# Moving one node tile from the dense to the edge-pair path in a two-layer graph attention plus expert FFN kernel

A Trainium2 kernel in raw Bass, reviewed for correctness before it was run.

## The reference

~~~python
import numpy as np
import jax
import jax.numpy as jnp
def _softmax(x, axis=-1):
    return jax.nn.softmax(x, axis=axis)
def _gelu(x):
    return jax.nn.gelu(x, approximate=True)
def _silu(x):
    return jax.nn.silu(x)
def _sigmoid(x):
    return jax.nn.sigmoid(x)
def _layernorm(x, axis=-1, eps=1e-05):
    m = jnp.mean(x, axis=axis, keepdims=True)
    v = jnp.var(x, axis=axis, keepdims=True)
    return (x - m) / jnp.sqrt(v + eps)
def _scatter_add(tgt, idx, src, axis=0):
    return tgt.at[idx].add(src)
def _segment_sum(src, seg, n):
    return jax.ops.segment_sum(src, seg, n)
kernel_name = 'mk_gnn_ffn_d1_gnn_r32_6d5f16'
def setup_inputs(seed: int=0):
    np.random.seed(seed)
    _w = jnp.asarray
    def _rec_inputs():
        import jax
        import jax.numpy as jnp
        _gk = jax.random.key(seed)
        x = -8.776e-05 + 1 * jax.random.normal(jax.random.fold_in(_gk, 1), (3125, 256), jnp.float32)
        _s = jax.random.randint(jax.random.fold_in(_gk, 2), (25000,), 0, 3125, jnp.int32)
        _d = jax.random.randint(jax.random.fold_in(_gk, 3), (25000,), 0, 3125, jnp.int32)
        _loop = jnp.arange(3125, dtype=jnp.int32)
        src = jnp.concatenate([_s, _d, _loop])
        dst = jnp.concatenate([_d, _s, _loop])
        _o = jnp.argsort(dst, stable=True)
        src = src[_o]
        dst = dst[_o]
        return (x, src, dst)
    x, src, dst = _rec_inputs()
    def _L0_gnn_setup():
        import jax, jax.numpy as jnp
        import numpy as np
        N = 625
        E = 10000
        D_IN = 256
        HID = 64
        HEADS = 4
        D_OUT = 256
        EPS = 1e-05
        SLOPE = 0.2
        def _gat(x, src, dst, W, a_src, a_dst, b, heads, ch, concat):
            n = x.shape[0]
            h = (x @ W).reshape(n, heads, ch)
            es = (h * a_src).sum(-1)
            ed = (h * a_dst).sum(-1)
            e = jax.nn.leaky_relu(es[src] + ed[dst], SLOPE)
            m = jax.ops.segment_max(e, dst, num_segments=n)
            w = jnp.exp(e - m[dst])
            den = jax.ops.segment_sum(w, dst, num_segments=n)
            alpha = w / den[dst]
            msg = h[src] * alpha[:, :, None]
            out = jax.ops.segment_sum(msg, dst, num_segments=n)
            out = out.reshape(n, heads * ch) if concat else out.mean(axis=1)
            return out + b
        def _layernorm(x, g, b):
            mu = x.mean(-1, keepdims=True)
            v = ((x - mu) ** 2).mean(-1, keepdims=True)
            return (x - mu) * jax.lax.rsqrt(v + EPS) * g + b
        key = jax.random.key(seed)
        ks = jax.random.split(key, 10)
        def glorot(k, shape):
            fan_in, fan_out = (shape[0], int(np.prod(shape[1:])))
            s = np.sqrt(2.0 / (fan_in + fan_out)).astype(np.float32)
            return jax.random.normal(k, shape, dtype=jnp.float32) * s
        x = jax.random.normal(ks[0], (N, D_IN), dtype=jnp.float32)
        edge_index = jax.random.randint(ks[1], (2, E), 0, N, dtype=jnp.int64)
        return {'x': x, 'edge_index': edge_index, 'W1': glorot(ks[2], (D_IN, HEADS * HID)), 'a1_src': glorot(ks[3], (HEADS, HID)), 'a1_dst': glorot(ks[4], (HEADS, HID)), 'b1': jnp.zeros((HEADS * HID,), jnp.float32), 'ln_g': jnp.ones((HEADS * HID,), jnp.float32), 'ln_b': jnp.zeros((HEADS * HID,), jnp.float32), 'W2': glorot(ks[5], (HEADS * HID, D_OUT)), 'a2_src': glorot(ks[6], (1, D_OUT)), 'a2_dst': glorot(ks[7], (1, D_OUT)), 'b2': jnp.zeros((D_OUT,), jnp.float32)}
    _L0_gnn_all = _L0_gnn_setup()
    _L0_gnn_in = {k: v for k, v in _L0_gnn_all.items() if k in ('W1', 'a1_src', 'a1_dst', 'b1', 'ln_g', 'ln_b', 'W2', 'a2_src', 'a2_dst', 'b2')}
    del _L0_gnn_all
    def _L0_ffn_setup():
        import jax, jax.numpy as jnp
        import numpy as np
        TOP_K = 2
        LN_EPS = 1e-05
        key = jax.random.key(seed)
        ks = jax.random.split(key, 8)
        B, S, D, E, H = (16, 1024, 256, 8, 1024)
        x = jax.random.normal(ks[0], (B, S, D), dtype=jnp.float32)
        Wr = jax.random.normal(ks[1], (D, E), dtype=jnp.float32) * 0.1
        br = jnp.zeros((E,), dtype=jnp.float32)
        ln_g = jnp.ones((E, D), dtype=jnp.float32)
        ln_b = jnp.zeros((E, D), dtype=jnp.float32)
        W1 = jax.random.normal(ks[2], (E, D, H), dtype=jnp.float32) * (1.0 / np.sqrt(D))
        b1 = jnp.zeros((E, H), dtype=jnp.float32)
        W2 = jax.random.normal(ks[3], (E, H, D), dtype=jnp.float32) * (1.0 / np.sqrt(H))
        b2 = jnp.zeros((E, D), dtype=jnp.float32)
        return {'x': x, 'Wr': Wr, 'br': br, 'ln_g': ln_g, 'ln_b': ln_b, 'W1': W1, 'b1': b1, 'W2': W2, 'b2': b2}
    _L0_ffn_all = _L0_ffn_setup()
    _L0_ffn_in = {k: v for k, v in _L0_ffn_all.items() if k in ('Wr', 'br', 'ln_g', 'ln_b', 'W1', 'b1', 'W2', 'b2')}
    del _L0_ffn_all
    return {'x': x, 'src': src, 'dst': dst, 'L0_gnn_W1': _L0_gnn_in['W1'], 'L0_gnn_a1_src': _L0_gnn_in['a1_src'], 'L0_gnn_a1_dst': _L0_gnn_in['a1_dst'], 'L0_gnn_b1': _L0_gnn_in['b1'], 'L0_gnn_ln_g': _L0_gnn_in['ln_g'], 'L0_gnn_ln_b': _L0_gnn_in['ln_b'], 'L0_gnn_W2': _L0_gnn_in['W2'], 'L0_gnn_a2_src': _L0_gnn_in['a2_src'], 'L0_gnn_a2_dst': _L0_gnn_in['a2_dst'], 'L0_gnn_b2': _L0_gnn_in['b2'], 'L0_ffn_Wr': _L0_ffn_in['Wr'], 'L0_ffn_br': _L0_ffn_in['br'], 'L0_ffn_ln_g': _L0_ffn_in['ln_g'], 'L0_ffn_ln_b': _L0_ffn_in['ln_b'], 'L0_ffn_W1': _L0_ffn_in['W1'], 'L0_ffn_b1': _L0_ffn_in['b1'], 'L0_ffn_W2': _L0_ffn_in['W2'], 'L0_ffn_b2': _L0_ffn_in['b2']}
def reference(x, src, dst, L0_gnn_W1, L0_gnn_a1_src, L0_gnn_a1_dst, L0_gnn_b1, L0_gnn_ln_g, L0_gnn_ln_b, L0_gnn_W2, L0_gnn_a2_src, L0_gnn_a2_dst, L0_gnn_b2, L0_ffn_Wr, L0_ffn_br, L0_ffn_ln_g, L0_ffn_ln_b, L0_ffn_W1, L0_ffn_b1, L0_ffn_W2, L0_ffn_b2):
    import jax
    import jax.numpy as jnp
    def _L0_gnn_ref(x, edge_index, W1, a1_src, a1_dst, b1, ln_g, ln_b, W2, a2_src, a2_dst, b2):
        import jax, jax.numpy as jnp
        import numpy as np
        N = 625
        E = 10000
        D_IN = 256
        HID = 64
        HEADS = 4
        D_OUT = 256
        EPS = 1e-05
        SLOPE = 0.2
        def _gat(x, src, dst, W, a_src, a_dst, b, heads, ch, concat):
            n = x.shape[0]
            h = (x @ W).reshape(n, heads, ch)
            es = (h * a_src).sum(-1)
            ed = (h * a_dst).sum(-1)
            e = jax.nn.leaky_relu(es[src] + ed[dst], SLOPE)
            m = jax.ops.segment_max(e, dst, num_segments=n)
            w = jnp.exp(e - m[dst])
            den = jax.ops.segment_sum(w, dst, num_segments=n)
            alpha = w / den[dst]
            msg = h[src] * alpha[:, :, None]
            out = jax.ops.segment_sum(msg, dst, num_segments=n)
            out = out.reshape(n, heads * ch) if concat else out.mean(axis=1)
            return out + b
        def _layernorm(x, g, b):
            mu = x.mean(-1, keepdims=True)
            v = ((x - mu) ** 2).mean(-1, keepdims=True)
            return (x - mu) * jax.lax.rsqrt(v + EPS) * g + b
        loops = jnp.arange(N, dtype=edge_index.dtype)
        src = jnp.concatenate([edge_index[0], loops])
        dst = jnp.concatenate([edge_index[1], loops])
        h = _gat(x, src, dst, W1, a1_src, a1_dst, b1, HEADS, HID, True)
        h = jax.nn.relu(_layernorm(h, ln_g, ln_b))
        out = _gat(h, src, dst, W2, a2_src, a2_dst, b2, 1, D_OUT, False)
        return out
    def _L0_ffn_ref(x, Wr, br, ln_g, ln_b, W1, b1, W2, b2):
        import jax, jax.numpy as jnp
        import numpy as np
        TOP_K = 2
        LN_EPS = 1e-05
        B, S, D = x.shape
        N = B * S
        xt = x.reshape(N, D)
        logits = xt @ Wr + br
        probs = jax.nn.softmax(logits, axis=-1)
        top_p, top_idx = jax.lax.top_k(probs, TOP_K)
        weights = top_p / top_p.sum(axis=-1, keepdims=True)
        mu = xt.mean(axis=-1, keepdims=True)
        var = ((xt - mu) ** 2).mean(axis=-1, keepdims=True)
        xn = (xt - mu) * jax.lax.rsqrt(var + LN_EPS)
        xe = xn[None, :, :] * ln_g[:, None, :] + ln_b[:, None, :]
        h = jax.nn.gelu(jnp.einsum('end,edh->enh', xe, W1) + b1[:, None, :], approximate=False)
        y = jnp.einsum('enh,ehd->end', h, W2) + b2[:, None, :]
        y_tok = jnp.transpose(y, (1, 0, 2))
        sel = jnp.take_along_axis(y_tok, top_idx[:, :, None], axis=1)
        out = (weights[:, :, None] * sel).sum(axis=1)
        return out.reshape(B, S, D)
    edge_index = jnp.stack([src, dst])
    x = x + _L0_gnn_ref(_layernorm(x, axis=-1), edge_index, L0_gnn_W1, L0_gnn_a1_src, L0_gnn_a1_dst, L0_gnn_b1, L0_gnn_ln_g, L0_gnn_ln_b, L0_gnn_W2, L0_gnn_a2_src, L0_gnn_a2_dst, L0_gnn_b2)
    x = x + _L0_ffn_ref(_layernorm(x, axis=-1)[None], L0_ffn_Wr, L0_ffn_br, L0_ffn_ln_g, L0_ffn_ln_b, L0_ffn_W1, L0_ffn_b1, L0_ffn_W2, L0_ffn_b2)[0]
    return x
_drawn_inputs = setup_inputs
def setup_inputs(seed=0):
    import zlib
    import numpy as np
    out = dict(_drawn_inputs(seed))
    spreads = {'L0_gnn_b1': (0.0, 0.1),
     'L0_gnn_ln_g': (1.0, 0.2),
     'L0_gnn_ln_b': (0.0, 0.1),
     'L0_gnn_b2': (0.0, 0.1),
     'L0_ffn_br': (0.0, 0.1),
     'L0_ffn_ln_g': (1.0, 0.2),
     'L0_ffn_ln_b': (0.0, 0.1),
     'L0_ffn_b1': (0.0, 0.1),
     'L0_ffn_b2': (0.0, 0.1)}
    factors = {}
    for name, (base, spread) in spreads.items():
        noise = np.random.default_rng([zlib.crc32(name.encode()), seed]).standard_normal(out[name].shape)
        drawn = base * np.exp(spread * noise) if base else spread * noise
        out[name] = jnp.asarray(drawn.astype(out[name].dtype))
    for name, factor in factors.items():
        out[name] = (out[name] * factor).astype(out[name].dtype)
    return out
~~~

## The kernel before

This version passed the check below.

Parts that the change does not touch are left out, as marked.

~~~python
import numpy as np
import concourse.bass as bass
from concourse import mybir
from contextlib import ExitStack
P = 128
N, D = 3125, 256
HEADS, CH = 4, 64
E_IN = 53125
LOOPS = 625
EXPERTS, HID = 8, 1024
SLOPE, EPS = 0.2, 1e-5
NT = (N + P - 1) // P
LAST = N - (NT - 1) * P
NPAD = NT * P
ROWS = (E_IN + P - 1) // P
LOOP_ROWS = (LOOPS + P - 1) // P
EMPTY_ROW = ROWS + LOOP_ROWS
PAD_ROWS = EMPTY_ROW + 1
PAD_DST = 9999
WIN = 16
PER_TILE = P // WIN
NW = (N + WIN - 1) // WIN
NO_DST = NW * WIN
VISITS = 3
RUN = 32
KEYS = NT * WIN
SPAN = 3
WCOLS = NT * PER_TILE
W1T = HEADS * (CH + 1)
T1W = W1T + HEADS
W2T = D + 1
T2W = W2T + 1
GENW = W1T
SPREAD = 60.0
ND = 13
DW = ND * PER_TILE
B1 = ((0, 1),) + tuple((t, min(3, ND - t)) for t in range(1, ND, 3))
B2 = tuple((t, min(2, ND - t)) for t in range(0, ND, 2))
Q1, Q2 = len(B1) * NT, len(B2) * NT
PAIR = 5
PW = 2 * WIN
PAIRS = (NW - DW) // 2
EDGE_TILES = range(ND, NT)
GROUP_N, GROUP_V = (DW, PAIRS), (VISITS, PAIR)
GROUP_R = tuple(n * P // RUN for n in GROUP_V)
PER_STEP = 3
SLOTS1 = 3
SLOTS2 = 8
ROW_SLOTS = (3, 4)
W_AT, W_PAIR = SLOTS1 * HEADS * 384, PAIR * P
W2_AT = 3328
MAX_TILES = (2 * N + EXPERTS * (P - 1)) // P + EXPERTS - 1
SLOT_TILES = 96
CHOICE_ROWS = 2 * NPAD
SET = 5
FC = HID // P
XCHUNKS = (0, 6, 12, 18, NT)
BIG = 3.0e38
GCOLS = 424
GBATCH = GCOLS // 4
assert max(GROUP_N) <= P and DW * VISITS <= 512 and PAIR * P <= (PAD_ROWS - ROWS) * P
assert LOOP_ROWS <= ND and (NW - DW) % 2 == 0
assert MAX_TILES + NT + 1 <= SLOT_TILES
def windows_of(t):
    return [t * PER_TILE + i for i in range(PER_TILE) if t * PER_TILE + i < NW]
def visits_of(b):
    t0, k = B1[b]
    return [(w, v) for t in range(t0, t0 + k) for w in windows_of(t) for v in range(VISITS)]
FIRST_VISITS = visits_of(0)
N_FIRST = len(FIRST_VISITS)
VISITS_AT = {}
_u = N_FIRST
for _b in range(1, len(B1)):
    for _n, (_w, _v) in enumerate(visits_of(_b)):
        VISITS_AT.setdefault((_b - 1) * NT + _n // PER_STEP, []).append((_w, _v, _u))
        _u += 1
def last_pair(t):
    return min((t - ND + 1) * PER_TILE // 2, PAIRS) - 1
PAIR1 = [28 + p * 86 // PAIRS for p in range(PAIRS)]
PAIR2 = [3 + p * 160 // PAIRS for p in range(PAIRS)]
def at_step(steps):
    table = {}
    for n, q in enumerate(steps):
        table.setdefault(q, []).append(n)
    return table
PAIR1_AT, PAIR2_AT = at_step(PAIR1), at_step(PAIR2)
USES = [("window", w) for w in windows_of(0)]
for _q in range(Q1):
    USES += [("window", w) for w, v, u in VISITS_AT.get(_q, ()) if v == 0]
    USES += [("pair", p) for p in PAIR1_AT.get(_q, ())]
USE_OF = {_use: _n for _n, _use in enumerate(USES)}
class Group:
    def __init__(self, tiles, dense, end):
        self.tiles, self.dense, self.end = list(tiles), dense, end
def plan1():
    groups = [Group(range(t0, t0 + k), True, NT * (b + 1)) for b, (t0, k) in enumerate(B1)]
    for t in range(ND, NT, 2):
        tl = range(t, min(t + 2, NT))
        groups.append(Group(tl, False, PAIR1[last_pair(tl[-1])]))
    for g in groups:
        n = len(g.tiles)
        g.spread = [g.end + 1 + 2 * i for i in range(n)] if g.dense else []
        g.copy = [q + 2 for q in g.spread]
        g.norm = [q + 3 for q in g.spread] if g.dense else [g.end + 3 + i for i in range(n)]
        g.root = g.norm[-1] + 1
        g.refine = g.root + 1
    groups.sort(key=lambda g: g.refine)
    taken = [q for g in groups for q in g.spread]
    last = 0
    for g in groups:
        g.turn = []
        for i in range(len(g.tiles)):
            q = max(last + 2, g.refine + 1)
            while any(a - 2 < q < a + 3 for a in taken):
                q += 1
            g.turn.append(q)
            last = q
    return groups
def plan2():
    groups = [Group(range(t0, t0 + k), True, NT * (j + 1)) for j, (t0, k) in enumerate(B2)]
    groups += [Group([t], False, PAIR2[last_pair(t)] + 2) for t in EDGE_TILES]
    groups.sort(key=lambda g: g.end)
    last = turn = 0
    for g in groups:
        g.copy = []
        for i in range(len(g.tiles)):
            last = max(last + 1, g.end + 1 + 2 * i)
            g.copy.append(last)
        g.norm = [q + 1 for q in g.copy]
        g.root = g.norm[-1] + 1
        g.refine = g.root + 1
        g.turn = []
        for i in range(len(g.tiles)):
            turn = max(turn + 2, g.refine + 3)
            g.turn.append(turn)
    return groups
G1, G2 = plan1(), plan2()
ORDER1 = [t for g in G1 for t in g.tiles]
ORDER2 = [t for g in G2 for t in g.tiles]
E1 = {t: e for e, t in enumerate(ORDER1)}
E2 = {t: e for e, t in enumerate(ORDER2)}
ROOT1 = {id(g): n for n, g in enumerate(sorted(G1, key=lambda g: g.root))}
ROOTS2 = {(id(g), k): 4 + len(G1) + n + 1 for n, (_, g, k) in
          enumerate(sorted(((g.root + 2 * k, g, k) for g in G2 for k in range(2)), key=lambda a: (a[0], a[2], G2.index(a[1]))))}
END1 = max(g.turn[-1] for g in G1) + 8
END2 = max(g.turn[-1] for g in G2) + 8
def tiles_at(groups, what, q, late=0):
    return [(g, i, t) for g in groups for i, t in enumerate(g.tiles) if i < len(what(g)) and what(g)[i] + late == q]
SPREADS_BEFORE, TURNS_BEFORE = {}, {}
_a = _b = 0
for _q in range(END1):
    for _g, _i, _t in tiles_at(G1, lambda g: g.spread, _q):
        SPREADS_BEFORE["spread", _t], TURNS_BEFORE["spread", _t] = _a, _b
        _a += 1
    for _g, _i, _t in tiles_at(G1, lambda g: g.turn, _q):
        SPREADS_BEFORE["turn", _t], TURNS_BEFORE["turn", _t] = _a, _b
        _b += 1
ROWS_AT = {1 + 2 * _k: f"edge{_k}" for _k in range((len(EDGE_TILES) + 3) // 4)}
for _j in range(1, len(B2)):
    ROWS_AT[(_j - 1) * NT + 9] = _j
ROWS_OF, LOGITS_BEFORE, ROWS_BEFORE = {}, {}, {}
_a, _b = B1[0][1] + 1, 0
for _q in range(END2):
    if _q in ROWS_AT:
        ROWS_OF[_q], LOGITS_BEFORE["rows", _q] = _a, _b
        _a += 1
    for _g, _i, _t in tiles_at(G2, lambda g: g.turn, _q, 3):
        ROWS_BEFORE[_t] = _a
        _b += 1
VB2 = [B1[0][1]] + [ROWS_OF[(j - 1) * NT + 9] for j in range(1, len(B2))]
def build(nc, x, src, dst, g_w1, g_a1s, g_a1d, g_b1, g_lng, g_lnb, g_w2, g_a2s, g_a2d, g_b2,
          f_wr, f_br, f_lng, f_lnb, f_w1, f_b1, f_w2, f_b2, out):
    f32, i32, bf16, f16, u16 = (mybir.dt.float32, mybir.dt.int32, mybir.dt.bfloat16, mybir.dt.float16, mybir.dt.uint16)
    ALU, ACT, AX = mybir.AluOpType, mybir.ActivationFunctionType, mybir.AxisListType
    RED = bass.bass_isa.ReduceOp
    ds = bass.ds
    def dram(name, shape, dt=f32):
        return nc.dram_tensor(name, shape, dt, kind="Internal").ap()
    escr = dram("edge_runs", (PAD_ROWS * P, 1), i32)
    v_rows = dram("v_rows", (NT, HEADS, P))
    v_pairs = dram("v_pairs", (len(EDGE_TILES), P // PW, HEADS, PW))
    c_all = dram("counts_all", (2, NT, P, NT, P), u16)
    rows1 = dram("rows_1", (NPAD, T1W))
    rows2 = dram("rows_2", (NPAD, T2W))
    gen = dram("general_sums", (NPAD, GENW))
    xtab = dram("xtab", (NPAD, D))
    ytab = dram("ytab", (CHOICE_ROWS + P, D))
    with ExitStack() as ctx:
        def sb(name, shape, dt=f32):
            return ctx.enter_context(nc.sbuf_tensor(name, shape, dt))
        def sem(name):
            return ctx.enter_context(nc.semaphore(name))
        def sems(name, n):
            return [sem(f"{name}{k}") for k in range(n)]
        slots = sb("slots", [P, NT, T1W])
        h2t = sb("h2t", [P, NT, T2W])
        arena = sb("arena", [P, 12800])
        ring_a = sb("ring_a", [P, W_AT + 2 * W_PAIR])
        spare = sb("spare", [P, 2048])
        vbb = sb("vbb", [P, max(4096, 2560 + PAIR * T1W)])
        ohs = sb("ohs", [P, 4, VISITS, P], bf16)
        ohk = sb("ohk", [P, 8, KEYS], bf16)
        lo_s = sb("lo_s", [P, DW, VISITS], bf16)
        kk_s = sb("kk_s", [P, VISITS, DW])
        XB = sb("XB", [P, 2, 2, W1T])
        XE = sb("XE", [P, 2, 2, W1T])
        orow = sb("orow", [P, 5, D])
        xr = orow[:, 2:4, :]
        xn = sb("xn", [P, 4, D])
        xnT = sb("xnT", [P, 4, 2, P])
        st6 = sb("st6", [P, NT, 6])
        mv = sb("mv", [P, NT, 2])
        rstd = sb("rstd", [P, NT])
        vpe = sb("vpe", [P, NT])
        root = sb("root", [P, NT])
        rs1 = sb("rs1", [P, NT])
        rt2 = sb("rt2", [P, NT])
        tmp_c = sb("tmp_c", [P, NT])
        tmp_b = sb("tmp_b", [P, NT])
        rden = sb("rden", [P, 2, HEADS])
        es1 = sb("es1", [P, NT, HEADS])
        ed1 = sb("ed1", [P, NT, HEADS])
        es2 = h2t[:, :, W2T:W2T + 1]
        ed2 = sb("ed2", [P, NT, 1])
        p1 = sb("p1", [P, NT, HEADS])
        u1 = slots[:, :, W1T:T1W]
        v1 = sb("v1", [P, NT, HEADS])
        p2 = sb("p2", [P, NT, 1])
        pu2 = sb("pu2", [P, NT, 1])
        np2 = sb("np2", [P, NT, 1])
        v2 = sb("v2", [P, NT, 1])
        mm8 = sb("mm8", [P, 2 * HEADS])
        mx8 = sb("mx8", [2 * HEADS, 1])
        M8 = sb("M8", [P, 2 * HEADS])
        nm2 = sb("nm2", [P, 2])
        idx_e = sb("idx_e", [P, PAIRS * PAIR], i32)
        dst_e = sb("dst_e", [P, PAIRS * PAIR])
        hit = sb("hit", [P, PAIR * HEADS * PW])
        pe2 = sb("pe2", [P, 2, 2, PAIR])
        glx = sb("glx", [P, 16], i32)
        w1a = sb("w1a", [P, 2, D + 2 * HEADS])
        w2a = sb("w2a", [P, 2, D + 2])
        wr = sb("wr", [P, 2, EXPERTS])
        b1r = sb("b1r", [P, D])
        b2r = sb("b2r", [P, D])
        brr = sb("brr", [P, EXPERTS])
        vecs = sb("vecs", [P, P])
        cols = sb("cols", [P, 100])
        ident = sb("ident", [P, P])
        ones = sb("ones", [P, P])
        upper = sb("upper", [P, P])
        iota_i = ring_a[:, 0:KEYS].bitcast(i32)
        iota_w = sb("iota_w", [P, WCOLS])
        iota_p = iota_w[:, 0:P]
        iota_b = sb("iota_b", [P, P], bf16)
        iota_k = sb("iota_k", [P, KEYS], f16)
        wbase = sb("wbase", [P, WCOLS])
        part_i = sb("part_i", [P, 1], i32)
        part_f = sb("part_f", [P, 1])
        wb_p = sb("wb_p", [P, 2])
        edges = ring_a[:, 4 * 1024:4 * 1024 + 4 * ROWS]
        d_i, s_i, pk = (edges[:, k * ROWS:(k + 1) * ROWS].bitcast(i32) for k in range(3))
        d_f = edges[:, 3 * ROWS:4 * ROWS]
        pk_pad = sb("pk_pad", [P, 6], i32)
        dn_i = sb("dn_i", [P, 2], i32)
        ends_f = sb("ends_f", [P, 2])
        ends_i = sb("ends_i", [P, 2], i32)
        wfl = sb("wfl", [P, 2])
        wfk = sb("wfk", [P, SPAN])
        thk = sb("thk", [P, SPAN])
        cntk = sb("cntk", [P, SPAN])
        stw = sb("stw", [P, 4])
        r0_i = sb("r0_i", [P, 2], i32)
        r0_f = sb("r0_f", [P, 2])
        rows_i = sb("rows_i", [P, 2, max(GROUP_R)], i32)
        bad = sb("bad", [P, 4])
        fl_f = sb("fl_f", [P, 4])
        flags = sb("flags", [P, 2], i32)
        lg = sb("lg", [P, NT, EXPERTS])
        top = sb("top", [P, 2, NT])
        first = sb("first", [P, NT])
        gate = sb("gate", [P, 2, NT])
        valid = sb("valid", [P, NT])
        iota_m8 = sb("iota_m8", [P, EXPERTS])
        pos = sb("pos", [P, 2, NT])
        pos_i = sb("pos_i", [P, 2, NT], i32)
        pa = sb("pa", [P, 2, NT])
        pb = sb("pb", [P, 2, NT])
        pai = sb("pai", [P, 2, NT], i32)
        pbi = sb("pbi", [P, 2, NT], i32)
        cid = sb("cid", [P, 2, NT])
        cid_i = sb("cid_i", [P, 2, NT], i32)
        nt_i = sb("nt_i", [P, EXPERTS], i32)
        ntf = sb("ntf", [P, EXPERTS])
        ecum = sb("ecum", [P, EXPERTS])
        ebase = sb("ebase", [P, EXPERTS])
        etab = sb("etab", [P, 2, EXPERTS], i32)
        slot_g = sb("slot_g", [P, SLOT_TILES], i32)
        slot_s = vecs[:, 0:SLOT_TILES].bitcast(i32)
        gi = sb("gi", [P, 1], i32)
        si = sb("si", [P, 1], i32)
        arena_u = arena[:, :].bitcast(u16)
        C1 = [arena_u[:, (b % 2) * 9600:(b % 2) * 9600 + NT * k * P].rearrange("p (h n) -> p h n", h=NT) for b, (_, k) in enumerate(B1)]
        C2 = [arena_u[:, a:a + 6400].rearrange("p (t h n) -> p t h n", t=2, h=NT) for a in (9600, 0)]
        GL1 = [a.rearrange("p (k c) -> p k c", k=PAIR) for a in
               (arena[:, 9600:9600 + PAIR * T1W], arena[:, 11000:11000 + PAIR * T1W], vbb[:, 2560:2560 + PAIR * T1W])]
        GL2 = [arena[:, a:a + PAIR * T2W].rearrange("p (k c) -> p k c", k=PAIR) for a in (9600, 11000, 8000, 3200)]
        fw1 = [vbb[:, 2048:4096].rearrange("p (k n) -> p k n", k=2), arena[:, 5248:7296].rearrange("p (k n) -> p k n", k=2)]
        fw2 = [spare[:, :].rearrange("p (f n) -> p f n", f=FC),
               arena[:, 7296:9344].rearrange("p (f n) -> p f n", f=FC)]
        slots_f = slots[:, :, :].rearrange("p t c -> p (t c)")
        h2f = h2t[:, :, :].rearrange("p t c -> p (t c)")
        F, F2 = h2f[:, 600:600 + WCOLS], h2f[:, 800:800 + WCOLS]
        EC0, EC1 = GROUP_V[0] * P, GROUP_V[1] * P
        Gk = [h2f[:, 1000:1000 + EC0].bitcast(i32), h2f[:, 1000 + EC0:1000 + EC0 + EC1].bitcast(i32)]
        EDGE = 1000 + EC0 + EC1
        u_lo, u_hi, u_d = (h2f[:, EDGE + k * EC0:EDGE + (k + 1) * EC0].bitcast(i32) for k in range(3))
        f_lo, f_dl, f_v, f_kk = (h2f[:, EDGE + (3 + k) * EC0:EDGE + (4 + k) * EC0] for k in range(4))
        u_src, u_dst = (h2f[:, EDGE + k * EC1:EDGE + (k + 1) * EC1].bitcast(i32) for k in range(2))
        f_src, f_pdl, f_pv = (h2f[:, EDGE + (2 + k) * EC1:EDGE + (3 + k) * EC1] for k in range(3))
        junk = [arena[:, 8000 + k * ROWS:8000 + (k + 1) * ROWS] for k in range(SPAN + 1)]
        g_dl, g_ok = (arena[:, 8000 + k * GCOLS:8000 + (k + 1) * GCOLS] for k in range(2))
        S1 = [ring_a[:, k * HEADS * 384:(k + 1) * HEADS * 384] for k in range(SLOTS1)]
        S2 = [ring_a[:, k * 256:(k + 1) * 256] for k in range(SLOTS2)]
        W1 = [ring_a[:, W_AT + k * W_PAIR:W_AT + (k + 1) * W_PAIR].rearrange("p (e c) -> p e c", c=P) for k in range(2)]
        W2 = [ring_a[:, W2_AT + k * W_PAIR:W2_AT + (k + 1) * W_PAIR].rearrange("p (e c) -> p e c", c=P) for k in range(P // PW)]
        vb1 = vbb[:, 0:1536].rearrange("p (t h n) -> p t h n", h=HEADS, n=P)
        ve1 = [vbb[:, 1536 + k * 512:1536 + (k + 1) * 512] for k in range(2)]
        vb2 = [vbb[:, k * 256:(k + 1) * 256] for k in range(2)]
        ve2 = vbb[:, 512:512 + len(EDGE_TILES) * P]
        vT = F2[0:NT * HEADS, 0:P]
        Wg = ring_a[:, 0:NT * P].rearrange("p (s n) -> p s n", s=NT)
        OT = spare[:, 0:HEADS * 384].rearrange("p (h n) -> p h n", h=HEADS)
        Ct = spare[:, 0:1600].bitcast(u16).rearrange("p (s n) -> p s n", s=NT)
        gd_f, glo_f, ghi_f, gkk_f = (spare[:, k * GCOLS:(k + 1) * GCOLS] for k in range(4))
        a12 = spare[:, 0:4 * D].rearrange("p (l s c) -> p l s c", l=2, s=2)
        prod = spare[:, 4 * D:8 * D].rearrange("p (k s c) -> p k s c", k=2, s=2)
        ohb = h2f[:, 0:2 * NT * P].rearrange("p (k t n) -> p k t n", k=2, t=NT)
        oha = arena[:, 0:2 * NT * SLOT_TILES].rearrange("p (k t n) -> p k t n", k=2, t=NT)
        hid = ring_a[:, 0:HID].rearrange("p (f n) -> p f n", n=P)
        xg = ring_a[:, HID:HID + D]
        xeT = ring_a[:, HID + D:HID + 2 * D].rearrange("p (k n) -> p k n", k=2)
        ys = ring_a[:, HID + 2 * D:HID + 3 * D]
        yl = [arena[:, i * SET * 2 * D:(i + 1) * SET * 2 * D].rearrange("p (t c) -> p t c", t=SET) for i in range(NT // SET)]
        gb_u = orow[:, 0, 0:KEYS // 2].bitcast(u16).rearrange("p (h d) -> p h d", d=WIN)
        dst_g = [d_i, slots_f[:, 0:ROWS].bitcast(i32)]
        src_g = [s_i, slots_f[:, ROWS:2 * ROWS].bitcast(i32)]
        pk_g = [pk, slots_f[:, 2 * ROWS:3 * ROWS].bitcast(i32)]
        dl_g = [(g_dl, g_ok), (slots_f[:, 3 * ROWS:3 * ROWS + GCOLS], slots_f[:, 5 * ROWS:5 * ROWS + GCOLS])]
        lg2, ohm, cand, inc, pos_e = (ring_a[:, W2_AT + k * 200:W2_AT + (k + 1) * 200].rearrange("p (t e) -> p t e", e=EXPERTS) for k in range(5))
        slot_f, slot_e = (ring_a[:, W2_AT + 1400 + k * SLOT_TILES:W2_AT + 1400 + (k + 1) * SLOT_TILES] for k in range(2))
        oh = ring_a[:, W2_AT + 1000:W2_AT + 1400].rearrange("p (k t e) -> p k t e", k=2, e=EXPERTS)
        fb2 = vbb[:, 0:2 * D].rearrange("p (c n) -> p c n", c=2)
        edB = orow[:, 1, 0:P]
        diag = orow[:, 1, P:2 * P]
        gz = xr[:, 0, 0:NT]
        gl = xr[:, 0, 32:32 + NT]
        gm = xr[:, 0, 64:64 + NT]
        ge = xr[:, 0, 96:96 + NT]
        gmx = xr[:, 0, 128:129]
        gmy = xr[:, 0, 129:130]
        bank = [ctx.enter_context(nc.psum_tensor(f"bank{k}", [P, 512], f32)) for k in range(8)]
        HB = (0, 1, 4, 5)
        KEY_BANKS = ((0, 1), (6, 7))
        s_x = sems("x_loaded", 5)
        s_dst = sem("dst_loaded")
        s_srcl = sem("src_loaded")
        s_dn = sem("dst_next_loaded")
        s_w = sem("graph_weights_loaded")
        s_vec = sem("vectors_loaded")
        s_pool = sem("pool_constants")
        s_zero = sem("tail_zeroed")
        s_dve = sem("dve_chain")
# ... lines 374 to 495 left out
        def slot_of(n):
            if n < PAIRS:
                k = n % ROW_SLOTS[0]
                return GL1[k], s_g[k], 16 * PAIR * (n // ROW_SLOTS[0] + 1)
            k = (n - PAIRS) % ROW_SLOTS[1]
            before = len(range(k, PAIRS, ROW_SLOTS[0])) if k < ROW_SLOTS[0] else 0
            return GL2[k], s_g[k], 16 * PAIR * (before + (n - PAIRS) // ROW_SLOTS[1] + 1)
        def block_of(t):
            return next(b for b, (t0, k) in enumerate(B1) if t0 <= t < t0 + k)
# ... lines 505 to 520 left out
        def _(sp):
# ... lines 522 to 567 left out
            for q in range(END1):
# ... lines 569 to 579 left out
                for t in EDGE_TILES:
                    if t >= ND + 2 and q == PAIR1[last_pair(t - 2)]:
                        edge_tile_rows(t)
                if q == (len(B1) - 1) * NT + 3:
# ... lines 584 to 586 left out
                    load_counts(0)
                if q == Q1:
                    sp.wait_ge(s_a, Q1)
                    load_counts(1)
                    sp.dma_start(fw1[0], f_w1[0].rearrange("(k p) n -> p k n", p=P)).then_inc(s_fw[0], 16)
                for g, i, t in tiles_at(G1, turn_of, q, 6):
                    sp.wait_ge(s_HS, NT + E1[t] + 1)
# ... lines 594 to 597 left out
            for q in range(END2):
# ... lines 599 to 604 left out
                if q % NT == 0 and 0 < q // NT < len(B2) - 1:
                    sp.wait_ge(s_a, Q1 + q)
                    load_counts(q // NT + 1)
                if q == Q2:
                    sp.wait_ge(s_a, Q1 + Q2)
                    sp.dma_start(fb2[:, 0, :], f_b2[0:1, :].partition_broadcast(P)).then_inc(s_fw[0], 16)
                    sp.dma_start(fb2[:, 1, :], f_b2[1:2, :].partition_broadcast(P)).then_inc(s_fw[1], 16)
                    sp.dma_start(fw1[1], f_w1[1].rearrange("(k p) n -> p k n", p=P)).then_inc(s_fw[1], 16)
                    sp.dma_start(fw2[1], f_w2[1].rearrange("(k p) n -> p k n", p=P)).then_inc(s_fw[1], 16)
                for g, i, t in tiles_at(G2, turn_of, q, 1):
# ... lines 615 to 617 left out
            with sp.Fori(1, EXPERTS // 2) as j:
                for c in range(2):
                    e = j * 2 + c
                    sp.wait_ge(s_fwu, e - 1)
                    sp.dma_start(fw1[c][:, :, :], f_w1[ds(e, 1)].rearrange("o (k p) n -> p (o k) n", p=P)).then_inc(s_fw[c], 16)
                    sp.dma_start(fw2[c][:, :, :], f_w2[ds(e, 1)].rearrange("o (k p) n -> p (o k) n", p=P)).then_inc(s_fw[c], 16)
                    sp.dma_start(fb2[:, c, :], f_b2[ds(e, 1), :].partition_broadcast(P)).then_inc(s_fw[c], 16)
# ... lines 625 to 632 left out
        def _(pool):
# ... lines 634 to 650 left out
            def general_layer(layer, heads):
                with pool.Fori(0, NT) as t:
                    for h in range(heads):
                        with pool.Fori(0, P) as n:
                            at = t * (heads * P) + (h * P + n)
                            pool.wait_ge(s_gmx[layer], at + 1)
                            pool.sem_inc(s_mark, 1)
                            pool.partition_all_reduce(gmy, gmx, P, RED.max).then_inc(s_gma[layer], 1)
            def gather_rows(n, table, width):
                to, s_in, _ = slot_of(n)
                m = n % PAIRS
                before = n - ROW_SLOTS[n // PAIRS] if m >= ROW_SLOTS[n // PAIRS] else -1
                for k in range(PAIR):
                    after(pool, s_pv, before * PAIR + k + 1 if before >= 0 else 0)
# ... lines 665 to 673 left out
            pool.wait_ge(s_lk, 2)
            for n in range(PAIRS):
                gather_rows(n, rows1, T1W)
            pool.wait_ge(s_mm, Q1 * HEADS)
            pool.wait_ge(s_pv, PAIRS * PAIR)
            pool.memset(ring_a[:, W2_AT:W2_AT + P // PW * W_PAIR], 0.0).then_inc(s_wz, 1)
            pool.wait_ge(s_ht, 16 * NT)
            for n in range(PAIRS, PAIRS + ROW_SLOTS[1]):
                gather_rows(n, rows2, T2W)
            pool.wait_ge(s_fl, 2)
# ... lines 684 to 686 left out
            pool.wait_ge(s_gen, 2)
            for n in range(PAIRS + ROW_SLOTS[1], 2 * PAIRS):
                gather_rows(n, rows2, T2W)
            for k in range(2):
# ... lines 691 to 717 left out
        def _(act):
# ... lines 719 to 904 left out
            def hooks2(q):
                for g, i, t in tiles_at(G2, copy_of, q):
                    e = E2[t]
                    after(act, s_on, ND + e - 1)
                    if g.dense:
                        j = t // 2
                        act.wait_ge(s_mm, Q1 * HEADS + (j + 1) * NT)
                        sums = bank[(j % 2) * 2 + t % 2]
                    else:
                        act.wait_ge(s_pv, (PAIRS + last_pair(t) + 1) * PAIR)
                        sums = bank[4 + t % 2]
                    act.activation(XB[:, e % 2, 0, 0:W2T], sums[:, 0:W2T], ACT.Copy).then_inc(s_xb, 1)
# ... lines 917 to 935 left out
            def exponents(p):
                n = PAIRS + p
                g, s_in, there = slot_of(n)
                act.wait_ge(s_in, there)
# ... lines 940 to 944 left out
            for j, (t0, k) in enumerate(B2):
                for s in range(NT):
                    m = q2
                    if s == 0:
                        act.wait_ge(s_vbs, VB2[j] + 1)
                    after(act, s_mm, (Q1 * HEADS + m - SLOTS2 + 1) if m >= SLOTS2 else 0)
                    act.activation(S2[m % SLOTS2][:, 0:k * P], vb2[j % 2][:, 0:k * P], ACT.Relu,
                                   scale=pu2[:, s, 0:1], bias=np2[:, s, 0:1]).then_inc(s_r, 1)
# ... lines 953 to 983 left out
        def _(pe):
# ... lines 985 to 1151 left out
            pe.wait_ge(s_cw, DW)
            pe.wait_ge(s_qd, PAIRS)
            with pe.If(wide2 > 0):
                general_build(1)
# ... lines 1156 to 1169 left out
            def edge_pair2(p):
                t, k = ND + p // (P // PW), p % (P // PW)
                if k == 0 and t - 2 >= ND:
                    pe.wait_ge(s_xb, ND + E2[t - 2] + 1)
                pe.wait_ge(s_pw, PAIRS + p + 1)
                pair(PAIRS + p, W2T, lambda m: W2[k][:, m, :], bank[4 + t % 2], k == 0, p == last_pair(t))
            def hooks2(q):
                for g, i, t in tiles_at(G2, turn_of, q):
# ... lines 1178 to 1194 left out
            for j, (t0, kt) in enumerate(B2):
                for s in range(NT):
                    if s == 0 and j >= 2:
                        pe.wait_ge(s_xb, ND + E2[B2[j - 2][0] + B2[j - 2][1] - 1] + 1)
                    pe.wait_ge(s_a, Q1 + q2 + 1)
                    for i in range(kt):
                        ins = pe.matmul(bank[(j % 2) * 2 + i][:, 0:W2T], S2[q2 % SLOTS2][:, i * P:(i + 1) * P], h2t[:, s, 0:W2T],
# ... lines 1202 to 1230 left out
            with pe.Fori(0, EXPERTS // 2) as j:
                for c in range(2):
# ... lines 1233 to 1237 left out
                    with pe.Fori(0, n_e) as i:
                        g = b_e + i
                        pe.wait_ge(s_xe, g + 1)
                        for f in range(FC):
                            for k in range(2):
                                ins = pe.matmul(bank[HB[f // 2]][:, (f % 2) * P:(f % 2 + 1) * P],
                                                fw1[c][:, k, f * P:(f + 1) * P], xeT[:, k, :], start=(k == 0), stop=(k == 1))
                            if f % 2:
                                ins.then_inc(s_h, 1)
# ... lines 1247 to 1253 left out
        def _(v):
# ... lines 1255 to 1414 left out
            def tables(layer, heads, es, ed, p, npv, vv):
                link(v.tensor_reduce(mm8[:, 0:heads], es[:, :, :].rearrange("p t h -> p h t"), AX.X, ALU.max))
                link(v.tensor_reduce(mm8[:, heads:2 * heads], es[:, :, :].rearrange("p t h -> p h t"), AX.X, ALU.min))
                link(v.tensor_scalar(mm8[:, heads:2 * heads], mm8[:, heads:2 * heads], -1.0, None, ALU.mult))
                v.sem_inc(s_m8, 1)
                v.wait_ge(s_mT, layer + 1)
                link(v.tensor_reduce(mx8[0:2 * heads, :], bank[6][0:2 * heads, 0:P], AX.X, ALU.max))
                v.sem_inc(s_mx, 1)
                v.wait_ge(s_mb, layer + 1)
# ... lines 1424 to 1426 left out
                link(v.tensor_tensor(vv[:, :, :], ed[:, :, :], top_, ALU.add))
                v.tensor_scalar(npv[:, :, :], npv[:, :, :], -SPREAD - 4.0, None, ALU.max)
                if layer:
                    v.tensor_scalar(nm2[:, 0:1], M8[:, 0:1], -1.0, None, ALU.mult)
                    v.tensor_scalar(nm2[:, 1:2], M8[:, 0:1], -SLOPE, None, ALU.mult)
                link(v.tensor_scalar(vv[:, :, :], vv[:, :, :], 0.0, None, ALU.max))
                v.sem_inc(s_em, 1)
                link(v.tensor_tensor(fl_f[:, 0:heads], M8[:, 0:heads], M8[:, heads:2 * heads], ALU.add))
                link(v.tensor_reduce(fl_f[:, 0:1], fl_f[:, 0:heads], AX.X, ALU.max))
                link(v.tensor_scalar(fl_f[:, 0:1], fl_f[:, 0:1], SPREAD, None, ALU.is_gt))
                if layer == 0:
# ... lines 1438 to 1489 left out
            def general_layer(layer, heads, es, ed):
                ed_flat = ed[:, :, :].rearrange("p t h -> p (t h)")
                with v.Fori(0, NT) as t:
                    for h in range(heads):
# ... lines 1494 to 1501 left out
                        with v.Fori(0, P) as n:
# ... lines 1503 to 1508 left out
                            at_once(v.tensor_scalar(gz, es[:, :, h], edB[:, ds(n, 1)], None, ALU.add), 1)
                            at_once(v.scalar_tensor_tensor(gz, gz, SLOPE, gz, ALU.mult, ALU.max), 2)
                            at_once(v.tensor_tensor(gm, gz, gl, ALU.add), 3)
                            at_once(v.tensor_reduce(gmx, gm, AX.X, ALU.max), 4)
                            v.sem_inc(s_gmx[layer], 1)
                            v.wait_ge(s_gma[layer], at + 1)
# ... lines 1515 to 1535 left out
            def hits(n, copies):
                p, m = n % PAIRS, copies * PW
                after(v, s_pw, n)
                o = hit[:, 0:PAIR * m]
# ... lines 1540 to 1543 left out
            def pair_weights1(p):
# ... lines 1545 to 1554 left out
                link(v.tensor_tensor(w.rearrange("p e (h d) -> p e h d", h=HEADS),
                                     g[:, :, W1T:T1W].unsqueeze(3).broadcast_to([P, PAIR, HEADS, PW]),
                                     ve1[t % 2][:, k * m:(k + 1) * m].rearrange("p (h d) -> p h d", h=HEADS).unsqueeze(1).broadcast_to([P, PAIR, HEADS, PW]),
                                     ALU.mult))
                v.scalar_tensor_tensor(w, w, 1.0, o, ALU.max, ALU.mult).then_inc(s_pw, 1)
            def pair_weights2(p):
                n = PAIRS + p
                t, k = ND + p // (P // PW), p % (P // PW)
                if p == 0:
# ... lines 1564 to 1575 left out
                link(v.tensor_tensor(w, of_edge(pe2[:, n % 2, 1, :]), ve2[:, c:c + PW].unsqueeze(1).broadcast_to([P, PAIR, PW]), ALU.mult))
                link(v.tensor_tensor(w, w, of_edge(pe2[:, n % 2, 0, :]), ALU.max))
                v.tensor_tensor(w, w, o, ALU.mult).then_inc(s_pw, 1)
            def hooks1(q):
                for g, i, t in tiles_at(G1, norm_of, q):
                    if g.dense:
                        v.wait_ge(s_xb, t + 1)
                        v.wait_ge(s_gl[t % 2], 16 * (t // 2 + 1))
                        X = XB[:, t % 2, ds(bad1, 1), :]
                        o, s_done = orow[:, i, :], s_on
                    else:
                        v.wait_ge(s_qd, last_pair(t) + 1)
                        v.wait_ge(s_ge1[i], 16 * ((t - ND) // 2 + 1))
                        X = XE[:, i, ds(bad1, 1), :]
                        o, s_done = orow[:, 3 + i, :], s_oe
                    X = X.rearrange("p o (h c) -> p (o h) c", c=CH + 1)
                    rd = rden[:, i % 2, :]
                    link(v.tensor_scalar(rd, X[:, :, CH], 1e-37, None, ALU.max))
                    link(v.reciprocal(rd, rd))
                    link(v.tensor_tensor(o.rearrange("p (h c) -> p h c", c=CH), X[:, :, 0:CH],
# ... lines 1596 to 1618 left out
            for b, (t0, k) in enumerate(B1):
                for s in range(NT):
# ... lines 1621 to 1629 left out
                    v.scalar_tensor_tensor(a, a, 1.0, C1[b][:, s, 0:k * P].unsqueeze(1).broadcast_to([P, HEADS, k * P]),
                                           ALU.max, ALU.mult).then_inc(s_a, 1)
                    if b == 0 and s + 2 < NT:
                        scale(s + 2)
# ... lines 1634 to 1653 left out
            def hooks2(q):
                for g, i, t in tiles_at(G2, norm_of, q):
# ... lines 1656 to 1659 left out
                    X = XB[:, e % 2, ds(wide2, 1), 0:W2T].rearrange("p o c -> p (o c)")
                    rd = rden[:, e % 2, 0:1]
                    v.tensor_tensor(xr[:, e % 2, :], xr[:, e % 2, :], b2r[:, :], ALU.add)
                    link(v.tensor_scalar(rd, X[:, D:D + 1], 1e-37, None, ALU.max))
                    link(v.reciprocal(rd, rd))
                    link(v.scalar_tensor_tensor(slots[:, t, 0:D], X[:, 0:D], rd, xr[:, e % 2, :], ALU.mult, ALU.add))
# ... lines 1666 to 1694 left out
            for j, (t0, k) in enumerate(B2):
                for s in range(NT):
                    if s == 0:
                        v.wait_ge(s_cld[j % 2], 16 * sum(B2[a][1] for a in range(j % 2, j + 1, 2)))
                    q2 = j * NT + s
                    v.wait_ge(s_r, Q1 + q2 + 1)
                    a = S2[q2 % SLOTS2][:, 0:k * P].rearrange("p (t n) -> p t n", n=P)
                    v.scalar_tensor_tensor(a, a, p2[:, s, 0:1], C2[j % 2][:, 0:k, s, :], ALU.add, ALU.mult).then_inc(s_a, 1)
# ... lines 1703 to 1715 left out
            for k in range(2):
                l = (lg, lg2)[k]
                link(v.tensor_reduce(top[:, k, :], l[:, :, :], AX.X, ALU.max))
                link(v.tensor_tensor(cand[:, :, :], l[:, :, :], over_e(top[:, k, :]), ALU.is_equal))
                link(v.tensor_tensor(cand[:, :, :], cand[:, :, :], i8, ALU.mult))
# ... lines 1721 to 1741 left out
            link(v.tensor_scalar(nt_i[:, :], nt_i[:, :], 7, None, ALU.arith_shift_right))
            link(v.tensor_scalar(ntf[:, :], nt_i[:, :], 1.0, None, ALU.max))
            link(v.tensor_tensor_scan(ecum[:, :], ones[:, 0:EXPERTS], ntf[:, :], 0.0, ALU.mult, ALU.add))
            link(v.tensor_tensor(ebase[:, :], ecum[:, :], ntf[:, :], ALU.subtract))
# ... lines 1746 to 1768 left out
            link(v.tensor_scalar(slot_e[:, :], slot_f[:, :], 0.0, None, ALU.is_lt))
            link(v.tensor_scalar(slot_f[:, :], slot_f[:, :], 0.0, None, ALU.max))
            v.tensor_scalar(first[:, 0:1], part_f[:, :], float(CHOICE_ROWS), None, ALU.add)
            link(v.tensor_copy(slot_g[:, :], slot_f[:, :]))
# ... lines 1773 to 1827 left out
_INS = ['x', 'src', 'dst', 'L0_gnn_W1', 'L0_gnn_a1_src', 'L0_gnn_a1_dst', 'L0_gnn_b1', 'L0_gnn_ln_g', 'L0_gnn_ln_b',
# ... lines 1829 to 1835 left out
def kernel(**inputs):
# ... lines 1837 to 1841 left out
    for name in _INS:
# ... lines 1843 to 1846 left out
        args.append(nc.dram_tensor(f"in_{name}", a.shape, mybir.dt.from_np(a.dtype), kind="ExternalInput").ap())
    out = nc.dram_tensor("out_x", (N, D), mybir.dt.float32, kind="ExternalOutput").ap()
# ... lines 1849 to 1852 left out
~~~

## The change

The change rebalances the two ways in which attention sums are formed. Tile 12 leaves the dense count-matrix path and joins the tiles handled as gathered edge pairs, so the second layer needs one dense block fewer. The first layer's pair schedule is now expressed relative to `Q1`. The expert weight buffer in `vbb` moves up by 128 columns to make room for the extra edge tile's row in `ve2`.

~~~diff
--- before.py
+++ after.py
@@ -31,9 +31,9 @@
 W2T = D + 1
 T2W = W2T + 1
 GENW = W1T
 SPREAD = 60.0
-ND = 13
+ND = 12
 DW = ND * PER_TILE
 B1 = ((0, 1),) + tuple((t, min(3, ND - t)) for t in range(1, ND, 3))
 B2 = tuple((t, min(2, ND - t)) for t in range(0, ND, 2))
 Q1, Q2 = len(B1) * NT, len(B2) * NT
@@ -75,9 +75,9 @@
         VISITS_AT.setdefault((_b - 1) * NT + _n // PER_STEP, []).append((_w, _v, _u))
         _u += 1
 def last_pair(t):
     return min((t - ND + 1) * PER_TILE // 2, PAIRS) - 1
-PAIR1 = [28 + p * 86 // PAIRS for p in range(PAIRS)]
+PAIR1 = [Q1 - 95 + p * 86 // PAIRS for p in range(PAIRS)]
 PAIR2 = [3 + p * 160 // PAIRS for p in range(PAIRS)]
 def at_step(steps):
     table = {}
     for n, q in enumerate(steps):
@@ -196,9 +196,9 @@
         h2t = sb("h2t", [P, NT, T2W])
         arena = sb("arena", [P, 12800])
         ring_a = sb("ring_a", [P, W_AT + 2 * W_PAIR])
         spare = sb("spare", [P, 2048])
-        vbb = sb("vbb", [P, max(4096, 2560 + PAIR * T1W)])
+        vbb = sb("vbb", [P, max(4224, 2560 + PAIR * T1W)])
         ohs = sb("ohs", [P, 4, VISITS, P], bf16)
         ohk = sb("ohk", [P, 8, KEYS], bf16)
         lo_s = sb("lo_s", [P, DW, VISITS], bf16)
         kk_s = sb("kk_s", [P, VISITS, DW])
@@ -304,9 +304,9 @@
         C2 = [arena_u[:, a:a + 6400].rearrange("p (t h n) -> p t h n", t=2, h=NT) for a in (9600, 0)]
         GL1 = [a.rearrange("p (k c) -> p k c", k=PAIR) for a in
                (arena[:, 9600:9600 + PAIR * T1W], arena[:, 11000:11000 + PAIR * T1W], vbb[:, 2560:2560 + PAIR * T1W])]
         GL2 = [arena[:, a:a + PAIR * T2W].rearrange("p (k c) -> p k c", k=PAIR) for a in (9600, 11000, 8000, 3200)]
-        fw1 = [vbb[:, 2048:4096].rearrange("p (k n) -> p k n", k=2), arena[:, 5248:7296].rearrange("p (k n) -> p k n", k=2)]
+        fw1 = [vbb[:, 2176:4224].rearrange("p (k n) -> p k n", k=2), arena[:, 5248:7296].rearrange("p (k n) -> p k n", k=2)]
         fw2 = [spare[:, :].rearrange("p (f n) -> p f n", f=FC),
                arena[:, 7296:9344].rearrange("p (f n) -> p f n", f=FC)]
         slots_f = slots[:, :, :].rearrange("p t c -> p (t c)")
         h2f = h2t[:, :, :].rearrange("p t c -> p (t c)")
~~~

## The check

The check is the build for the chip, then a run in the instruction-level simulator with its race detector on. The run must end, and the outputs must be finite and agree with the reference within bounds. The ways it can end:

A. it passes
B. a data race: two accesses to the same memory (SBUF, PSUM or DRAM) that nothing orders, a PSUM bank conflict among them
C. a semaphore race: a wait that different increments can meet, or an increment or clear that is not ordered with a wait and can change what the wait sees
D. deadlock or hang: instructions wait on each other for ever, whether the build finds the cycle, the simulator stops, or the run times out
E. NaN or inf turns up in an output or on the way
F. wrong values: finite, but they differ from the reference by more than the check allows
G. a read of memory that was never written or still holds another tile's data, or an access out of bounds
H. the build refuses the kernel: no space, an operand or instruction that the hardware rules do not allow, or a check of the builder such as low-precision accumulation
I. the chip stops the program with an error

## The review, before the run

**Constants.**
- `DW` goes from 104 to 96, and `PAIRS` from 46 to 50.
- `EDGE_TILES` goes from 12 to 13 tiles.
- `B1` keeps five blocks, the last now `(10, 2)`, so `Q1` stays 125.
- `B2` drops from seven blocks to six, so `Q2` falls from 175 to 150.

**Safe: asserts and layout.**
- The module asserts hold: 96*3 is at most 512, `LOOP_ROWS` is 5, and NW-DW = 100 is even.
- `ve2` now ends at 512+13*128 = 2176, exactly where the new `fw1[0]` starts. `fw1[0]` ends at 4224, the new `vbb` width.
- SBUF grows by roughly half a KiB per partition. A rough total near 208,000 bytes stays under the roughly 212,800 usable.

**Safe: layer 1.**
- `PAIR1` runs from 30 to 114, below `Q1`. Loading `fw1[0]` at `Q1` after `s_a >= Q1` still follows the last pair, because the three `S1` slots keep PE within a few steps.
- The odd tile count gives a last group of one tile. `(t - ND) // 2 + 1` counts it correctly.
- `C1[4]` occupies `arena[0:3200]` and is dead after `Q1`.

**Safe: schedule tables and banks.**
- `ROWS_AT` gains a fourth edge entry at step 7. It does not collide with step 9.
- Pair banks `4 + t % 2` are released through `s_xb` of tile t-2. The copies of tiles 21 and 22 come before the first pairs of tiles 23 and 24.

**Least trusted: the end of layer 2.** `PAIR2 = [3 + p * 160 // PAIRS ...]` was not rescaled. It still reaches step 159, which was below the old `Q2` of 175 and is above the new 150. Pairs 46 to 49 fall at steps 150, 153, 156 and 159.

At `q == Q2`, SP runs `sp.wait_ge(s_a, Q1 + Q2)` and then loads `fw2[1]` into `arena[:, 7296:9344]`. `GL2` slot 2 is `arena[8000:9290]` (5*258 = 1290 columns), so the load overwrites that slot.

Layer 2 uses four slots, so slot 2 serves p = 2, 6, ..., 42, 46. Pair 46 is scheduled at 3 + 46*160//50 = 150.

The wait proves that DVE finished dense step 149. ACT's wait on `s_mm` with `SLOTS2 = 8` then proves that PE finished dense steps up to about 141. That covers pair 42 at step 137. It does not cover pair 46, whose matmuls read the slot as moving operand after `s_pw` reaches `PAIRS + 46 + 1`.

Nothing visible in SP's path waits on `s_pv` or on PE's pair 46. The Pool gather that fills the slot waits only for pair 42's `s_pv`, and the weight load does not wait for that gather's semaphore. So the `fw2[1]` DMA is unordered against the PE reads, and perhaps against the gather's write as well.

The old version had the same overlap but was safe. Its last pair was at step 159, and the wait implied PE progress to about step 167.

The other loads at `Q2` are harmless. `fb2` covers only the dead `vb2`. `fw1[1]` at 5248:7296 covers dead `C2[0]`. Slot 3 (3200:4490) and slots 0 and 1 (9600 and up) are untouched.

**Second doubt.** Pairs beyond `Q2` run only if each engine's tail loop over `range(Q2, END2)` also issues pair work, and those lines are not shown. If one engine issues pairs only in its dense loop, ACT's `act.wait_ge(s_pv, (PAIRS + last_pair(t) + 1) * PAIR)` for tile 23 would wait for ever. Even then the gather of pair 46 and the weight load might be two unordered writes to one range.

**Numerics.** The arithmetic is unchanged. If the timing corrupted the slot, values would be wrong too, but the race detector should speak first.

A 5%, B 80%, C 1%, D 8%, E 1%, F 2%, G 1%, H 2%, I 0%.

Forecast: B

## The result

The version deadlocked.

~~~text
DeadlockException: Deadlock detected!
simulate(): machine quiescent with 19 timeline(s) still parked — deadlock:
  core 0 I-14668: parked on SemWait { wait: SyncWait { sync_type: semaphore, id: 161, ant_name: Some("sums_by_node_in_sbuf"), wait_mode: sem_ge_imm, wait_value: Some(36), wait_reg: None }, receive_overhead_ns: 11 }
  core 0 I-2725: parked on SemWait { wait: SyncWait { sync_type: semaphore, id: 195, ant_name: Some("slot_onehot_ready"), wait_mode: sem_ge_imm, wait_value: Some(1), wait_reg: None }, receive_overhead_ns: 35 }
  core 0 I-2727: parked on DeviceAcquire { device: Engine { engine: Pool, component: WAIT_STAGE }, role: OTHER, parts: DeviceParts { mask: 65535, mode: 0 } }
  core 0 I-2729: parked on DeviceAcquire { device: Engine { engine: Pool, component: WAIT_STAGE }, role: OTHER, parts: DeviceParts { mask: 65535, mode: 0 } }
  core 0 I-2731: parked on DeviceAcquire { device: Engine { engine: Pool, component: WAIT_STAGE }, role: OTHER, parts: DeviceParts { mask: 65535, mode: 0 } }
  core 0 I-2733: parked on DeviceAcquire { device: Engine { engine: Pool, component: WAIT_STAGE }, role: OTHER, parts: DeviceParts { mask: 65535, mode: 0 } }
  core 0 I-2735: parked on DeviceAcquire { device: Engine { engine: Pool, component: WAIT_STAGE }, role: OTHER, parts: DeviceParts { mask: 65535, mode: 0 } }
  core 0 I-2737: parked on DeviceAcquire { device: Engine { engine: Pool, component: WAIT_STAGE }, role: OTHER, parts: DeviceParts { mask: 65535, mode: 0 } }
  core 0 I-2739: parked on DeviceAcquire { device: Engine { engine: Pool, component: WAIT_STAGE }, role: OTHER, parts: DeviceParts { mask: 65535, mode: 0 } }
  core 0 I-2741: parked on DeviceAcquire { device: Engine { engine: Pool, component: WAIT_STAGE }, role: OTHER, parts: DeviceParts { mask: 65535, mode: 0 } }
  core 0 I-461: parked on SemWait { wait: SyncWait { sync_type: semaphore, id: 125, ant_name: Some("xn_ready"), wait_mode: sem_ge_imm, wait_value: Some(72), wait_reg: None }, receive_overhead_ns: 0 }
  core 0 I-5332: parked on SemWait { wait: SyncWait { sync_type: semaphore, id: 181, ant_name: Some("pair_visits_summed"), wait_mode: sem_ge_imm, wait_value: Some(490), wait_reg: None }, receive_overhead_ns: 8 }
  core 0 I-5334: parked on DeviceAcquire { device: Engine { engine: Activation, component: WAIT_STAGE }, role: OTHER, parts: DeviceParts { mask: 65535, mode: 0 } }
  core 0 I-5336: parked on DeviceAcquire { device: Engine { engine: Activation, component: WAIT_STAGE }, role: OTHER, parts: DeviceParts { mask: 65535, mode: 0 } }
[cut]
~~~

## The repair

A later version passed the same check. Against the failing version:

~~~diff
--- before.py
+++ after.py
@@ -71,38 +71,38 @@
 VISITS_AT = {}
 _u = N_FIRST
 for _b in range(1, len(B1)):
     for _n, (_w, _v) in enumerate(visits_of(_b)):
         VISITS_AT.setdefault((_b - 1) * NT + _n // PER_STEP, []).append((_w, _v, _u))
         _u += 1
 def last_pair(t):
     return min((t - ND + 1) * PER_TILE // 2, PAIRS) - 1
 PAIR1 = [Q1 - 95 + p * 86 // PAIRS for p in range(PAIRS)]
-PAIR2 = [3 + p * 160 // PAIRS for p in range(PAIRS)]
+PAIR2 = [3 + p * (Q2 - 15) // PAIRS for p in range(PAIRS)]
 def at_step(steps):
     table = {}
     for n, q in enumerate(steps):
         table.setdefault(q, []).append(n)
     return table
 PAIR1_AT, PAIR2_AT = at_step(PAIR1), at_step(PAIR2)
 USES = [("window", w) for w in windows_of(0)]
 for _q in range(Q1):
     USES += [("window", w) for w, v, u in VISITS_AT.get(_q, ()) if v == 0]
     USES += [("pair", p) for p in PAIR1_AT.get(_q, ())]
 USE_OF = {_use: _n for _n, _use in enumerate(USES)}
 class Group:
     def __init__(self, tiles, dense, end):
         self.tiles, self.dense, self.end = list(tiles), dense, end
 def plan1():
     groups = [Group(range(t0, t0 + k), True, NT * (b + 1)) for b, (t0, k) in enumerate(B1)]
     for t in range(ND, NT, 2):
         tl = range(t, min(t + 2, NT))
-        groups.append(Group(tl, False, PAIR1[last_pair(tl[-1])]))
+        groups.append(Group(tl, False, PAIR1[last_pair(tl[-1])] + 8 * (2 - len(tl))))
     for g in groups:
         n = len(g.tiles)
         g.spread = [g.end + 1 + 2 * i for i in range(n)] if g.dense else []
         g.copy = [q + 2 for q in g.spread]
         g.norm = [q + 3 for q in g.spread] if g.dense else [g.end + 3 + i for i in range(n)]
         g.root = g.norm[-1] + 1
         g.refine = g.root + 1
     groups.sort(key=lambda g: g.refine)
     taken = [q for g in groups for q in g.spread]
~~~

## Which parts matter

Each of these was run through the same check:

- only the part of the repair at lines 80 to 80 (from `PAIR2 = [3 + p * 160 // PAIRS for p in range(PAIRS)]`) of the failing version: gave wrong values ("output 0 (3125, 256): relative error 5.728e-02 (under 2e-2 is asked for); farthest at (3081, 203): 1.14577054977417 for -0.8448964357376099")
- only the part of the repair at lines 99 to 99 (from `groups.append(Group(tl, False, PAIR1[last_pair(tl[-1])]))`) of the failing version: deadlocked, as before

## Why

**The fault.** Lowering `ND` from 13 to 12 changes two numbers that pull in opposite directions. `B2` drops from seven blocks to six, so `Q2` falls from 175 to 150. `PAIRS` rises from 46 to 50. The second-layer pair table kept a literal span:

`PAIR2 = [3 + p * 160 // PAIRS for p in range(PAIRS)]`

Before the change its last entry was 3 + 45*160//46 = 159, below 175. After it, pairs 46, 47, 48 and 49 land on steps 150, 153, 156 and 159. The dense loops of layer 2 run only steps 0 to 149. In PE's loop a table entry with a larger key is never looked up, and no assert objects.

**How the message arises.** `pair_visits_summed >= 490` matches `act.wait_ge(s_pv, (PAIRS + last_pair(t) + 1) * PAIR)`. Here 490/5 = 98 = 50 + 48, so `last_pair(t)` is 47 and `t` is 23. The parked instructions behind this wait are waiting to acquire the Activation wait stage.

In code order, `plan2` puts tile 23's copy at step 156, after ACT's dense loop. The work it needs, pairs 46 and 47, is tabled at 150 and 153. If those pairs are never issued, 96 pairs (50 + 46) have run and `s_pv` stops at 480. ACT therefore waits for 490 for ever.

Two of the other shown waits agree:
- `sums_by_node_in_sbuf >= 36` fits `s_xb` at `ND + E2[23] + 1` = 12 + 23 + 1. It is downstream of ACT's stuck copy.
- Pool's last gather (n = 99) needs `s_pv` of only 95*5 + 5 = 480. Pool can thus finish its gathers and park later, on `slot_onehot_ready`.

**The repair.** `PAIR2 = [3 + p * (Q2 - 15) // PAIRS for p in range(PAIRS)]` ends at 3 + 49*135//50 = 135, below 150. Run alone, it removed the deadlock, so it is a cure and not a way around the checker. It also moves pair 46 to step 127, well before the `fw2[1]` load at `Q2`.

The `+ 8 * (2 - len(tl))` line alone deadlocked as before, so it does not cure the hang. It cures a second fault that the hang hid: with `PAIR2` alone repaired, the values were wrong by 5.728e-02. Thirteen edge tiles leave tile 24 in a group of its own.

The likely mechanism is reuse of a row buffer. Group (22, 23) ends at `PAIR1[47]` = 110 and refines at 116. The turns of tiles 7 to 9 take steps 112, 114 and 116, so its own turns fall at 118 and 120. Tile 24 ends at `PAIR1[49]` = 114, so its norm falls at 117 and, with `i` = 0, writes `orow[:, 3 + i, :]`, the row that tile 22 used. Tile 22's row would thus be replaced one step before its turn. Adding 8 moves that norm to 125. If DVE also reads the row at the turn, both accesses are on DVE, whose `link` waits on `s_dve` order them, which would fit wrong values without a race report.

**Not settled.** The lines that issue pairs are left out, so which of ACT, DVE and PE skips them is inferred. The lines that consume `orow` are also left out. The worst row, 3081, lies in tile 24, while this reading corrupts tile 22 first and spreads through layer 2. Whether the failing version also raced on `arena[8000:9290]` is not shown.

## On a chip

The chip would hang too: ACT waits for a semaphore value that no issued instruction can supply. This rests on the code's arithmetic, on the simulator's message and on the Trainium skill's "Debugging Trainium Hangs", which lists an unsatisfiable set of semaphore waits as a usual cause of a kernel hang. No chip run is shown.

## The review in hindsight

The review named the cause but chose another letter. It found that `PAIR2` "was not rescaled", listed pairs 46 to 49 at steps 150 to 159 against a `Q2` of 150, and wrote that ACT's wait for tile 23 "would wait for ever". It then gave D 8% and B 80%.

The step that went wrong was the ranking. The race argument needs pair 46's matmuls to run after `Q2`. Yet the review itself said that pairs beyond `Q2` run "only if each engine's tail loop over `range(Q2, END2)` also issues pair work, and those lines are not shown". The forecast took that condition as met, or leaned on its fallback race.

The printed numbers leaned the other way. In the passing version the last pair sat at step 159 against a `Q2` of 175, so the tail loops had never needed to issue a pair. The version that passed was no evidence that they could. Nor did the fallback race, between the gather and the weight load, appear in the shown result.

The review also closed the odd edge-tile count too early: "`(t - ND) // 2 + 1` counts it correctly." That checks a semaphore value only. Working out `plan1` for groups (22, 23) and (24) gives tile 24's norm at 117, one step before tile 22's turn at 118, with both tiles assigned the same `orow` row. The run of the `PAIR2` part alone shows that a second fault was there.

## What to carry to other kernels

When a constant shortens a loop, recompute every table keyed by that loop's step and compare its largest key with the new bound; an entry past the end can be dropped in silence and leave a wait without its increment. If the old version never used a path, such as pair work after the dense loop, its pass says nothing about that path. When a count turns from even to odd, recheck the spacing of the short last group against buffers shared between groups, as well as the semaphore counts.
